# A change to a kernel

A Trainium2 kernel in raw Bass. Each change is traced through the code before it is run; then its result is given, and at the end why.

## The inputs

From the reference program:

~~~python
kernel_name = 'mk_adj_preln_d1_adj_r2_351932'
_drawn_inputs = setup_inputs
def setup_inputs(seed: int=0):
    np.random.seed(seed)
    _w = jnp.asarray
    def _rec_inputs():
        import jax
        import jax.numpy as jnp
        _gk = jax.random.key(seed)
        x = 0.0001732 + 1 * jax.random.normal(jax.random.fold_in(_gk, 1), (5120, 64), jnp.float32)
        _w = (1.0 + jnp.arange(5120, dtype=jnp.float32)) ** (-0.5)
        _w = _w / _w.mean()
        _pij = jnp.clip(0.00078125 * _w[:, None] * _w[None, :], 0.0, 1.0)
        _a = jax.random.uniform(jax.random.fold_in(_gk, 2), (5120, 5120)) < _pij
        _af = _a.astype(jnp.float32)
        _af = _af * jax.random.uniform(jax.random.fold_in(_gk, 3), (5120, 5120), jnp.float32, 0.05, 0.02)
        adj = _af
        return (x, adj)
    x, adj = _rec_inputs()
    def _L0_gnn_setup():
        import jax, jax.numpy as jnp
        import numpy as np
        N_USERS = 2048
        N_ITEMS = 3072
        EMB = 64
        LN_EPS = 1e-05
        key = jax.random.key(seed)
        ks = jax.random.split(key, 10)
        N = N_USERS + N_ITEMS
        ego = jax.random.normal(ks[0], (N, EMB), jnp.float32)
        adj = (jax.random.uniform(ks[1], (N, N), jnp.float32) < 0.01).astype(jnp.float32) * 0.02
        xav = float(np.sqrt(6.0 / (EMB + EMB)))
        W_u = jax.random.uniform(ks[2], (EMB, EMB), jnp.float32, -xav, xav)
        W_i = jax.random.uniform(ks[3], (EMB, EMB), jnp.float32, -xav, xav)
        diag_u = jax.random.uniform(ks[4], (N_USERS,), jnp.float32, 0.99, 1.01)
        diag_i = jax.random.uniform(ks[5], (N_ITEMS,), jnp.float32, 0.99, 1.01)
        par_u = jax.random.uniform(ks[6], (2,), jnp.float32, 0.0, 0.99)
        par_i = jax.random.uniform(ks[7], (2,), jnp.float32, 0.0, 0.99)
        ln_gamma = jnp.ones((EMB,), jnp.float32)
        ln_beta = jnp.zeros((EMB,), jnp.float32)
        return {'ego_embeddings': ego, 'adj': adj, 'W_u': W_u, 'diag_u': diag_u, 'par_u': par_u, 'W_i': W_i, 'diag_i': diag_i, 'par_i': par_i, 'ln_gamma': ln_gamma, 'ln_beta': ln_beta}
    _L0_gnn_all = _L0_gnn_setup()
    _L0_gnn_in = {k: v for k, v in _L0_gnn_all.items() if k in ('W_u', 'diag_u', 'par_u', 'W_i', 'diag_i', 'par_i', 'ln_gamma', 'ln_beta')}
    del _L0_gnn_all
    return {'x': x, 'adj': adj, 'L0_gnn_W_u': _L0_gnn_in['W_u'], 'L0_gnn_diag_u': _L0_gnn_in['diag_u'], 'L0_gnn_par_u': _L0_gnn_in['par_u'], 'L0_gnn_W_i': _L0_gnn_in['W_i'], 'L0_gnn_diag_i': _L0_gnn_in['diag_i'], 'L0_gnn_par_i': _L0_gnn_in['par_i'], 'L0_gnn_ln_gamma': _L0_gnn_in['ln_gamma'], 'L0_gnn_ln_beta': _L0_gnn_in['ln_beta']}
def setup_inputs(seed=0):
    import zlib
    import numpy as np
    out = dict(_drawn_inputs(seed))
    spreads = {'L0_gnn_ln_gamma': (1.0, 0.2), 'L0_gnn_ln_beta': (0.0, 0.1)}
    factors = {'L0_gnn_diag_u': 8.0, 'L0_gnn_W_i': 2.924, 'L0_gnn_diag_i': 8.0}
    for name, (base, spread) in spreads.items():
        noise = np.random.default_rng([zlib.crc32(name.encode()), seed]).standard_normal(out[name].shape)
        drawn = base * np.exp(spread * noise) if base else spread * noise
        out[name] = jnp.asarray(drawn.astype(out[name].dtype))
    for name, factor in factors.items():
        out[name] = (out[name] * factor).astype(out[name].dtype)
    return out
~~~

## The kernel

This version passes the check below.

~~~python
import itertools
from contextlib import ExitStack
import concourse.bass as bass
from concourse import mybir
P = 128
N = 5120
D = 64
N_USERS = 2048
Q = 32
QUADRANTS = P // Q
ROWS = 1024
GROUPS = N // ROWS
GT = ROWS // P
HALF = GT // 2
WIDE = 256
PANELS = N // WIDE
LAST = PANELS - 1
BLOCKS = WIDE // P
STRIPS = WIDE // Q
TURNED = GROUPS - 1
LOADED = GROUPS - 1
TILES = N // P
USER_GROUPS = N_USERS // ROWS
BANK = 512
GAMMA = TILES + 4
SMALL = GAMMA + 2 * D + 2 * P
UNITS = ((0, 4), (4, 8), (8, 16), (16, 24), (24, 32), (32, 40))
LATER = len(UNITS)
PAIRED = 4
WARM = 4
LN_EPS = 1e-5
F32 = mybir.dt.float32
ALU = mybir.AluOpType
ACT = mybir.ActivationFunctionType
AX = mybir.AxisListType
def gnn_layer(nc, x, small, adj_rows, adj_cols, out):
    ctx = ExitStack()
    with ctx:
        def sb(name, shape):
            return ctx.enter_context(nc.sbuf_tensor(name, shape, F32))
        def ps(name, shape):
            return ctx.enter_context(nc.psum_tensor(name, shape, F32))
        def sem(name):
            return ctx.enter_context(nc.semaphore(name))
        natural = sb("natural", [P, 2, GROUPS, GT, WIDE])
        strips = sb("strips", [P, 2, STRIPS, TURNED, GT, Q])
        cols = sb("cols", [P, 2, 2, BLOCKS, BANK])
        xs = sb("xs", [P, TILES, D])
        e = sb("e", [P, TILES, D])
        ident = sb("ident", [P, P])
        centre = sb("centre", [P, P])
        smalls = sb("smalls", [P, SMALL])
        diag_s = smalls[:, 0:TILES]
        par = smalls[:, TILES:TILES + 4].rearrange("p (n v) -> p n v", n=2)
        gamma_s = smalls[:, GAMMA:GAMMA + D]
        beta_s = smalls[:, GAMMA + D:GAMMA + 2 * D]
        wdiag = smalls[:, GAMMA + 2 * D:SMALL].rearrange("p (n c) -> p n c", n=2)
        eps = sb("eps", [P, 1])
        idle = sb("idle", [P, 1])
        centred = sb("centred", [P, HALF, GT, D])
        squares = sb("squares", [P, 2, GT, D])
        scaled = sb("scaled", [P, 2, GT, D])
        h_in = strips[:, 1].rearrange("p c m t i -> p (c m t i)")[:, 0:TILES * D].rearrange("p (t d) -> p t d", d=D)
        total = sb("total", [P, 2, GT])
        var = sb("var", [P, 2, GT])
        rstd = sb("rstd", [P, 2, GT])
        rstd_diag = sb("rstd_diag", [P, 2, GT])
        across = sb("across", [P, 2, BANK])
        h_across = natural[:, 0, 0].rearrange("p t c -> p (t c)").rearrange("p (m k q i) -> p m k q i", m=TURNED,
                                                                            k=HALF, q=QUADRANTS)
        t_high = sb("t_high", [D, WIDE])
        t_sum = sb("t_sum", [D, WIDE])
        t = centred.rearrange("p a (b u) d -> p a b u d", b=BLOCKS)
        h_acc = ps("h_acc", [P, GROUPS, BANK])
        t_acc = ps("t_acc", [P, 2, BANK])
        s_x = [sem(f"s_x{u}") for u in range(LATER)]
        s_small = sem("s_small")
        s_natural = [[sem(f"s_natural{a}{m}") for m in range(GROUPS)] for a in range(2)]
        s_cols = [sem(f"s_cols{a}") for a in range(2)]
        s_eps = sem("s_eps")
        s_idle = sem("s_idle")
        s_zero = sem("s_zero")
        s_ident = sem("s_ident")
        s_centre_part = sem("s_centre_part")
        s_centre = sem("s_centre")
        s_scale = sem("s_scale")
        s_total = sem("s_total")
        s_centred = sem("s_centred")
        s_squares = sem("s_squares")
        s_var = sem("s_var")
        s_std = sem("s_std")
        s_rstd = sem("s_rstd")
        s_rstd_diag = sem("s_rstd_diag")
        s_h = sem("s_h")
        s_turned = sem("s_turned")
        s_positive = sem("s_positive")
        s_dhw = sem("s_dhw")
        s_e_part = sem("s_e_part")
        s_e = sem("s_e")
        s_res_part = sem("s_res_part")
        s_res = sem("s_res")
        s_first = sem("s_first")
        s_strips = sem("s_strips")
        s_t_high = sem("s_t_high")
        s_t_sum = sem("s_t_sum")
        s_t_part = sem("s_t_part")
        s_t = sem("s_t")
        s_loaded_done = sem("s_loaded_done")
        s_strips_done = sem("s_strips_done")
        s_strips_last = sem("s_strips_last")
        s_o_low = sem("s_o_low")
        s_o_high = sem("s_o_high")
        s_o_loaded = sem("s_o_loaded")
        s_o_centred = sem("s_o_centred")
        s_o_gamma = sem("s_o_gamma")
        s_o_scaled = sem("s_o_scaled")
        s_o_added = sem("s_o_added")
        s_o_done = sem("s_o_done")
        s_out = sem("s_out")
        def pairs(eng, pair):
            with eng.Fori(PAIRED // 2, PANELS // 2 - 1) as i:
                pair(2 * i, i)
            pair(LAST - 1, LAST // 2)
        def firsts(g, m):
            return GROUPS * g + m + 1
        def firsts_0(g, m):
            if g == 0:
                return (1, 3, 5, 6, 7)[m]
            return (2, 4, 8, 9, 10)[m]
        def out_bank(m):
            return (t_acc[:, 0], t_acc[:, 1], h_acc[:, 0], h_acc[:, 1], h_acc[:, 2])[m]
        def strips_across(half, q):
            return (h_across[:, 2 * half:2 * half + 2, :, q:q + 2].rearrange("p m k q i -> p q (m k) i"),
                    h_acc[:, q:q + 2, 2 * P * half:2 * P * (half + 1)].rearrange("p q (k i) -> p q k i", i=Q))
        def rows_of(m):
            return slice(GT * m, GT * (m + 1))
        def unit(u):
            return slice(*UNITS[u])
        def of(buffer, u):
            lo, hi = UNITS[u]
            return buffer[:, u % 2, 0:hi - lo]
        def unit_bank(u):
            lo, hi = UNITS[u]
            return h_acc[:, u % GROUPS, 0:(hi - lo) * D]
        def centred_of(u):
            lo, hi = UNITS[u]
            at = lo // GT % HALF
            return centred[:, at, lo % GT:lo % GT + hi - lo]
        def by_tile(v):
            return v.unsqueeze(2).to_broadcast([P, v.shape[1], D])
        block = ctx.enter_context(nc.Block())
        @block.sync
        def _(sp):
            def load_x(u):
                sp.dma_start(xs[:, unit(u), :], x[:, unit(u), :]).then_inc(s_x[u], 16)
            def load_natural(g, m):
                sp.dma_start(natural[:, g % 2, m].rearrange("p t c -> p (t c)"),
                             adj_rows[g, m]).then_inc(s_natural[g % 2][m], 16)
            def load_cols(g):
                sp.dma_start(cols[:, g % 2].rearrange("p s b c -> p (s b c)"),
                             adj_cols[g]).then_inc(s_cols[g % 2], 16)
            load_x(0)
            sp.dma_start(smalls[:], small).then_inc(s_small, 16)
            load_natural(0, 0)
            load_x(3)
            load_natural(1, 0)
            load_x(4)
            load_x(5)
            for m in (1, 2):
                for g in range(2):
                    load_natural(g, m)
            for g in range(2):
                for m in (3, 4):
                    load_natural(g, m)
            load_cols(0)
            for g in range(2, PANELS):
                if g > PAIRED and g % 2 == 0:
                    sp.wait_ge(s_loaded_done, g - 2)
                    load_cols(g - 1)
                for m in range(GROUPS):
                    sp.wait_ge(s_first, firsts_0(g - 2, m) if g < 4 else firsts(g - 2, m))
                    if m < TURNED:
                        sp.wait_ge(s_strips, TURNED * (g - 2) + m + 1)
                    load_natural(g, m)
                if g == 2:
                    load_cols(1)
                if g < PAIRED:
                    sp.wait_ge(s_loaded_done, g - 1)
                    load_cols(g)
                elif g % 2:
                    sp.wait_ge(s_loaded_done, g - 2)
                    load_cols(g - 1)
            sp.wait_ge(s_loaded_done, LAST - 1)
            load_cols(LAST)
            for m in range(GROUPS):
                if m < LOADED:
                    sp.wait_ge(s_o_added, m + 1)
                else:
                    sp.wait_ge(s_o_done, 1)
                sp.dma_start(out[:, rows_of(m), :], xs[:, rows_of(m), :]).then_inc(s_out, 16)
            sp.wait_ge(s_out, 16 * GROUPS)
        @block.gpsimd
        def _(pool):
            nc.gpsimd.memset(eps[:], LN_EPS).then_inc(s_eps, 1)
            nc.gpsimd.memset(scaled[:, 0], 0.0).then_inc(s_idle, 1)
            nc.gpsimd.memset(ident[:], 0.0).then_inc(s_zero, 1)
            pool.wait_ge(s_zero, 1)
            nc.gpsimd.affine_select(out=ident[:], in_=ident[:], compare_op=ALU.not_equal, fill=1.0, base=0,
                                    pattern=[[-1, P]], channel_multiplier=1).then_inc(s_ident, 1)
            nc.gpsimd.memset(centre[:], 0.0).then_inc(s_zero, 1)
            pool.wait_ge(s_small, 16)
            for n, (lo, hi) in enumerate(((0, N_USERS // P), (N_USERS // P, TILES))):
                nc.gpsimd.tensor_scalar(diag_s[:, lo:hi], diag_s[:, lo:hi], par[:, n, 0:1], par[:, n, 1:2],
                                        ALU.mult, ALU.mult).then_inc(s_scale, 1)
            for m in range(GROUPS):
                pool.wait_ge(s_e, LATER)
                nc.gpsimd.tensor_tensor(xs[:, rows_of(m), :], xs[:, rows_of(m), :], h_in[:, rows_of(m), :],
                                        ALU.add).then_inc(s_res_part, 1)
            for m in range(GROUPS):
                pool.wait_ge(s_res_part, m + 1)
                nc.gpsimd.tensor_tensor(xs[:, rows_of(m), :], xs[:, rows_of(m), :],
                                        beta_s.unsqueeze(1).to_broadcast([P, GT, D]),
                                        ALU.add).then_inc(s_res, 1)
            pool.wait_ge(s_zero, 2)
            pool.wait_ge(s_res, GROUPS)
            for d in range(2):
                half = slice(D * d, D * (d + 1))
                nc.gpsimd.memset(centre[half, half], -1.0 / D).then_inc(s_centre_part, 1)
            pool.wait_ge(s_centre_part, 2)
            nc.gpsimd.affine_select(out=centre[:], in_=centre[:], compare_op=ALU.not_equal, fill=1.0 - 1.0 / D,
                                    base=0, pattern=[[-1, P]], channel_multiplier=1).then_inc(s_centre, 1)
            for m in range(LOADED):
                pool.wait_ge(s_o_scaled, m + 1)
                nc.gpsimd.tensor_tensor(xs[:, rows_of(m), :], scaled[:, m % 2], xs[:, rows_of(m), :],
                                        ALU.add).then_inc(s_o_added, 1)
        @block.scalar
        def _(act):
            for u in (1, 2):
                act.dma_start(xs[:, unit(u), :], x[:, unit(u), :]).then_inc(s_x[u], 16)
            act.wait_ge(s_eps, 1)
            nc.scalar.activation(idle[:], eps[:], ACT.Sqrt)
            def square(u):
                act.wait_ge(s_centred, u + 1)
                if u >= 2:
                    act.wait_ge(s_var, u - 1)
                nc.scalar.activation(of(squares, u), centred_of(u), ACT.Square).then_inc(s_squares, 1)
            def std(n, tiles=GT):
                act.wait_ge(s_var, n + 1)
                nc.scalar.activation(var[:, n % 2, 0:tiles], var[:, n % 2, 0:tiles], ACT.Sqrt, bias=eps[:],
                                     scale=1.0 / D).then_inc(s_std, 1)
            def positive(u):
                act.wait_ge(s_turned, u + 1)
                if u >= 2:
                    act.wait_ge(s_dhw, u - 1)
                lo, hi = UNITS[u]
                nc.scalar.activation(across[:, u % 2, 0:(hi - lo) * D], unit_bank(u),
                                     ACT.Relu).then_inc(s_positive, 1)
            def layer_input(u):
                act.wait_ge(s_rstd, u + 1)
                for n, k in enumerate(range(*UNITS[u])):
                    last = nc.scalar.activation(h_in[:, k], centred_of(u)[:, n], ACT.Relu,
                                                scale=rstd[:, u % 2, n:n + 1])
                last.then_inc(s_h, 1)
            def keep_t_high(g, a, done):
                act.wait_ge(s_first, done)
                if not (isinstance(g, int) and g == 0):
                    act.wait_ge(s_t_sum, g)
                nc.scalar.copy(t_high[:], t_acc[D:2 * D, a, 0:WIDE]).then_inc(s_t_high, 1)
            def spread_t(g, a):
                act.wait_ge(s_t_part, g + 1)
                for q in range(1, QUADRANTS):
                    part = t[Q * q:Q * (q + 1), a]
                    nc.scalar.copy(part[:, :, 0:QUADRANTS - q], t[0:Q, a, :, q:QUADRANTS])
                    last = nc.scalar.copy(part[:, :, QUADRANTS - q:QUADRANTS], t[0:Q, a, :, 0:q])
                last.then_inc(s_t, 1)
            def step(g, a, half):
                keep_t_high(g, a, firsts(g, GROUPS - 1))
                spread_t(g, a)
            def pair(g, half):
                for a in range(2):
                    step(g + a, a, half)
            square(0)
            positive(0)
            std(0, 4)
            square(1)
            layer_input(0)
            positive(1)
            std(1, 4)
            square(2)
            positive(2)
            layer_input(1)
            square(3)
            std(2)
            std(3)
            positive(3)
            square(4)
            layer_input(2)
            positive(4)
            std(4)
            layer_input(3)
            square(5)
            positive(5)
            std(5)
            layer_input(4)
            layer_input(5)
            for g in range(2):
                keep_t_high(g, g, firsts_0(g, GROUPS - 1))
                spread_t(g, g)
            for g in range(2, PAIRED):
                step(g, g % 2, g // 2)
            pairs(act, pair)
            def square_out(m):
                n = LATER + m
                act.wait_ge(s_o_centred, m + 1)
                act.wait_ge(s_var, n - 1)
                nc.scalar.activation(squares[:, n % 2], out_bank(m).rearrange("p (k d) -> p k d", d=D),
                                     ACT.Square).then_inc(s_squares, 1)
                std(n)
            act.wait_ge(s_strips_last, 1)
            for half in range(2):
                nc.scalar.copy(*strips_across(half, 0)).then_inc(s_o_low, 1)
            square_out(0)
            square_out(1)
            act.wait_ge(s_loaded_done, PANELS)
            nc.scalar.copy(across[:, 0], h_acc[:, LOADED]).then_inc(s_o_loaded, 1)
            for m in range(2, GROUPS):
                square_out(m)
        @block.vector
        def _(dve):
            def row_sums(u):
                dve.wait_ge(s_x[u], 16)
                nc.vector.tensor_reduce(of(total, u), xs[:, unit(u), :], AX.X, ALU.add).then_inc(s_total, 1)
            def centre_rows(u):
                dve.wait_ge(s_total, u + 1)
                if u == LATER - 1:
                    dve.wait_ge(s_h, 2)
                nc.vector.scalar_tensor_tensor(centred_of(u), by_tile(of(total, u)), -1.0 / D, xs[:, unit(u), :],
                                               ALU.mult, ALU.add).then_inc(s_centred, 1)
            def sum_squares(n, tiles=GT):
                dve.wait_ge(s_squares, n + 1)
                nc.vector.tensor_reduce(var[:, n % 2, 0:tiles], squares[:, n % 2, 0:tiles], AX.X,
                                        ALU.add).then_inc(s_var, 1)
            def inverse_deviation(n, tiles=GT):
                dve.wait_ge(s_std, n + 1)
                if 2 <= n < LATER:
                    dve.wait_ge(s_h, n - 1)
                nc.vector.reciprocal(rstd[:, n % 2, 0:tiles], var[:, n % 2, 0:tiles]).then_inc(s_rstd, 1)
                dve.wait_ge(s_rstd, n + 1)
                return by_tile(rstd[:, n % 2, 0:tiles])
            def scale_by_diag(u):
                if u == 0:
                    dve.wait_ge(s_scale, 2)
                nc.vector.tensor_tensor(of(rstd_diag, u), of(rstd, u), diag_s[:, unit(u)],
                                        ALU.mult).then_inc(s_rstd_diag, 1)
            def embed_part(u):
                dve.wait_ge(s_rstd_diag, u + 1)
                dve.wait_ge(s_dhw, u + 1)
                nc.vector.tensor_tensor(e[:, unit(u), :], unit_bank(u).rearrange("p (k d) -> p k d", d=D),
                                        by_tile(of(rstd_diag, u)), ALU.mult).then_inc(s_e_part, 1)
            def embed(u):
                dve.wait_ge(s_e_part, u + 1)
                dve.wait_ge(s_h, u + 1)
                nc.vector.tensor_tensor(e[:, unit(u), :], e[:, unit(u), :], h_in[:, unit(u), :],
                                        ALU.add).then_inc(s_e, 1)
            def turn_strips(g, a, half, m):
                dve.wait_ge(s_natural[a][m], 16 * (half + 1))
                if isinstance(g, int) and g == 1 and m == 0:
                    dve.wait_ge(s_res_part, GROUPS)
                if not (isinstance(g, int) and g < 2):
                    dve.wait_ge(s_strips_done, g - 1)
                nc.vector.transpose(strips[:, a, :, m].rearrange("p c t i -> p t c i"),
                                    natural[:, a, m].rearrange("p t (c j) -> p t c j", j=Q)).then_inc(s_strips, 1)
            def keep_t(g, a):
                dve.wait_ge(s_t_high, g + 1)
                if not (isinstance(g, int) and g == 0):
                    dve.wait_ge(s_t_part, g)
                nc.vector.tensor_tensor(t_sum[:], t_acc[0:D, a, 0:WIDE], t_high[:], ALU.add).then_inc(s_t_sum, 1)
                dve.wait_ge(s_t_sum, g + 1)
                if a == 1 and not (isinstance(g, int) and g < PAIRED):
                    dve.wait_ge(s_loaded_done, g - 1)
                for d in range(D // Q):
                    last = nc.vector.transpose(t[0:Q, a, :, :, Q * d:Q * (d + 1)],
                                               t_sum[Q * d:Q * (d + 1), :].rearrange("p (b u j) -> p b u j", b=BLOCKS,
                                                                                     j=Q))
                last.then_inc(s_t_part, 1)
            def step(g, a, half):
                for m in range(TURNED):
                    turn_strips(g, a, half, m)
                keep_t(g, a)
            def pair(g, half):
                for a in range(2):
                    for m in range(TURNED):
                        turn_strips(g + a, a, half, m)
                for a in range(2):
                    keep_t(g + a, a)
            def deviation(u):
                inverse_deviation(u, UNITS[u][1] - UNITS[u][0])
            row_sums(0)
            centre_rows(0)
            row_sums(1)
            sum_squares(0, 4)
            centre_rows(1)
            deviation(0)
            row_sums(2)
            sum_squares(1, 4)
            scale_by_diag(0)
            centre_rows(2)
            embed_part(0)
            deviation(1)
            embed(0)
            row_sums(3)
            centre_rows(3)
            scale_by_diag(1)
            sum_squares(2)
            sum_squares(3)
            embed_part(1)
            embed(1)
            row_sums(4)
            centre_rows(4)
            deviation(2)
            scale_by_diag(2)
            deviation(3)
            embed_part(2)
            row_sums(5)
            sum_squares(4)
            embed(2)
            scale_by_diag(3)
            centre_rows(5)
            deviation(4)
            embed_part(3)
            scale_by_diag(4)
            embed(3)
            sum_squares(5)
            turn_strips(0, 0, 0, 0)
            deviation(5)
            embed_part(4)
            scale_by_diag(5)
            embed(4)
            embed_part(5)
            embed(5)
            turn_strips(0, 0, 0, 1)
            keep_t(0, 0)
            turn_strips(0, 0, 0, 2)
            turn_strips(0, 0, 0, 3)
            for m in range(TURNED):
                turn_strips(1, 1, 0, m)
            keep_t(1, 1)
            for g in range(2, PAIRED):
                step(g, g % 2, g // 2)
            pairs(dve, pair)
            dve.wait_ge(s_strips_last, 1)
            for half in range(2):
                nc.vector.tensor_copy(*strips_across(half, 2)).then_inc(s_o_high, 1)
            gamma_rows = gamma_s.unsqueeze(1).to_broadcast([P, GT, D])
            for m in range(GROUPS):
                sum_squares(LATER + m)
                if m >= 2:
                    dve.wait_ge(s_o_added, m - 1)
                nc.vector.tensor_tensor(scaled[:, m % 2], out_bank(m).rearrange("p (k d) -> p k d", d=D),
                                        gamma_rows, ALU.mult).then_inc(s_o_gamma, 1)
                r = inverse_deviation(LATER + m)
                dve.wait_ge(s_o_gamma, m + 1)
                nc.vector.tensor_tensor(scaled[:, m % 2], scaled[:, m % 2], r, ALU.mult).then_inc(s_o_scaled, 1)
            dve.wait_ge(s_o_scaled, GROUPS)
            dve.wait_ge(s_res, GROUPS)
            nc.vector.tensor_tensor(xs[:, rows_of(LOADED), :], scaled[:, LOADED % 2], xs[:, rows_of(LOADED), :],
                                    ALU.add).then_inc(s_o_done, 1)
        @block.tensor
        def _(pe):
            def warm(rounds):
                for _ in range(rounds):
                    for s in range(2):
                        nc.tensor.matmul(t_acc[D * s:D * (s + 1), 1, 0:WIDE], scaled[:, 0, 0, :],
                                         scaled[:, 0, 0:HALF, :], start=True, stop=True)
            def turn_unit(u):
                if u == 0:
                    pe.wait_ge(s_ident, 1)
                pe.wait_ge(s_centred, u + 1)
                if u >= GROUPS:
                    pe.wait_ge(s_e_part, u - GROUPS + 1)
                lo, hi = UNITS[u]
                for b in range((hi - lo) // 2):
                    last = nc.tensor.transpose(unit_bank(u)[:, P * b:P * (b + 1)],
                                               centred_of(u)[:, 2 * b:2 * b + 2, :].rearrange("p k d -> p (k d)"),
                                               ident[:])
                last.then_inc(s_turned, 1)
            def weights(u):
                if u == 0:
                    pe.wait_ge(s_small, 16)
                pe.wait_ge(s_positive, u + 1)
                lo, hi = UNITS[u]
                for b in range((hi - lo) // 2):
                    last = nc.tensor.matmul(unit_bank(u)[:, P * b:P * (b + 1)], across[:, u % 2, P * b:P * (b + 1)],
                                            wdiag[:, int(lo >= N_USERS // P)], start=True, stop=True)
                last.then_inc(s_dhw, 1)
            def first(g, a, half, m, ks=range(HALF)):
                if ks[0] == 0:
                    pe.wait_ge(s_natural[a][m], 16 * (half + 1))
                if m == 0 and not (isinstance(g, int) and g < 2):
                    pe.wait_ge(s_t_sum, g - 1)
                for k in ks:
                    for s in range(2):
                        last = nc.tensor.matmul(t_acc[D * s:D * (s + 1), a, 0:WIDE], e[:, GT * m + 2 * k + s, :],
                                                natural[:, a, m, HALF * s + k],
                                                start=(m == 0 and k == 0),
                                                stop=(m == GROUPS - 1 and k == HALF - 1))
                if ks[-1] == HALF - 1:
                    last.then_inc(s_first, 1)
            def second_loaded(g, a, half):
                pe.wait_ge(s_cols[a], 16 * (half + 1))
                pe.wait_ge(s_t, g + 1)
                for b in range(BLOCKS):
                    for s in range(2):
                        last = nc.tensor.matmul(h_acc[D * s:D * (s + 1), LOADED], t[:, a, b, 0, :], cols[:, a, s, b],
                                                start=(isinstance(g, int) and g == 0 and b == 0),
                                                stop=(isinstance(g, int) and g == LAST and b == BLOCKS - 1),
                                                skip_group_check=True)
                last.then_inc(s_loaded_done, 1)
            def second_strips(g, a):
                pe.wait_ge(s_strips, TURNED * (g + 1))
                pe.wait_ge(s_t, g + 1)
                for b, u in itertools.product(range(BLOCKS), range(QUADRANTS)):
                    for q in range(QUADRANTS):
                        part = slice(Q * q, Q * (q + 1))
                        c = QUADRANTS * b + (q + u) % QUADRANTS
                        for s in range(2):
                            rows = strips[part, a, c, :, HALF * s:HALF * (s + 1)].rearrange("p m k i -> p m (k i)")
                            last = nc.tensor.matmul(h_acc[D * s:D * (s + 1), q],
                                                    t[part, a, b, u, :], rows,
                                                    start=(isinstance(g, int) and g == 0 and b == 0 and u == 0),
                                                    stop=(isinstance(g, int) and g == LAST and b == BLOCKS - 1
                                                          and u == QUADRANTS - 1),
                                                    skip_group_check=True)
                return last
            def step(g, a, half):
                for m in range(GROUPS):
                    first(g, a, half, m)
                second_loaded(g - 1, 1 - a, half - 1 + a)
                second_strips(g - 1, 1 - a).then_inc(s_strips_done, 1)
            def both_first(g, half):
                for a in range(2):
                    for m in range(GROUPS):
                        first(g + a, a, half, m)
            def pair(g, half):
                both_first(g, half)
                second_loaded(g, 0, half)
                for a in range(2):
                    second_strips(g + a, a).then_inc(s_strips_done, 1)
                second_loaded(g + 1, 1, half)
            def out_turn(m):
                if m == 0:
                    pe.wait_ge(s_centre, 1)
                    pe.wait_ge(s_t_sum, PANELS)
                if m == LOADED:
                    pe.wait_ge(s_o_loaded, 1)
                else:
                    half = 0 if m < 2 else 1
                    pe.wait_ge(s_o_low, half + 1)
                    pe.wait_ge(s_o_high, half + 1)
                for k in range(HALF):
                    part = across[:, 0, P * k:P * (k + 1)] if m == LOADED else h_across[:, m, k].rearrange(
                        "p q i -> p (q i)")
                    last = nc.tensor.matmul(out_bank(m)[:, P * k:P * (k + 1)], part, centre[:], start=True, stop=True)
                last.then_inc(s_o_centred, 1)
            pe.wait_ge(s_idle, 1)
            warm(WARM)
            turn_unit(0)
            turn_unit(1)
            weights(0)
            turn_unit(2)
            weights(1)
            weights(2)
            pe.wait_ge(s_e, 1)
            first(0, 0, 0, 0, range(2))
            turn_unit(3)
            first(1, 1, 0, 0, range(2))
            turn_unit(4)
            weights(3)
            pe.wait_ge(s_e, 2)
            first(0, 0, 0, 0, range(2, HALF))
            first(1, 1, 0, 0, range(2, HALF))
            pe.wait_ge(s_e, 3)
            first(0, 0, 0, 1)
            turn_unit(5)
            first(1, 1, 0, 1)
            weights(4)
            weights(5)
            for m in (2, 3, 4):
                pe.wait_ge(s_e, m + 2)
                first(0, 0, 0, m)
            for m in (2, 3, 4):
                first(1, 1, 0, m)
            second_loaded(0, 0, 0)
            second_strips(0, 0).then_inc(s_strips_done, 1)
            for g in range(2, PAIRED):
                step(g, g % 2, g // 2)
            second_strips(PAIRED - 1, 1).then_inc(s_strips_done, 1)
            second_loaded(PAIRED - 1, 1, PAIRED // 2 - 1)
            with pe.Fori(PAIRED // 2, PANELS // 2 - 1) as i:
                pair(2 * i, i)
            both_first(LAST - 1, LAST // 2)
            second_strips(LAST - 1, 0).then_inc(s_strips_done, 1)
            second_strips(LAST, 1).then_inc(s_strips_last, 1)
            second_loaded(LAST - 1, 0, LAST // 2)
            out_turn(0)
            out_turn(1)
            second_loaded(LAST, 1, LAST // 2)
            for m in range(2, GROUPS):
                out_turn(m)
def kernel(x, adj, L0_gnn_W_u, L0_gnn_diag_u, L0_gnn_par_u, L0_gnn_W_i, L0_gnn_diag_i, L0_gnn_par_i,
           L0_gnn_ln_gamma, L0_gnn_ln_beta):
    import concourse.bacc as bacc
    import numpy as np
    from concourse.bass_utils import run_bass_kernel_spmd
    def tiles(v):
        v = np.asarray(v)
        v = np.moveaxis(v.reshape(GROUPS, 2, HALF, P, *v.shape[1:]), (3, 0, 2, 1), (0, 1, 2, 3))
        return np.ascontiguousarray(v).reshape(P, TILES, *v.shape[4:])
    by_rows = np.asarray(adj).reshape(GROUPS, GT, P, PANELS, WIDE)
    by_cols = np.asarray(adj)[ROWS * LOADED:].reshape(2, BANK, PANELS, BLOCKS, P)
    small = np.zeros((P, SMALL), np.float32)
    small[:, 0:TILES] = tiles(np.concatenate([np.asarray(L0_gnn_diag_u), np.asarray(L0_gnn_diag_i)]))
    for n, (w, v) in enumerate(((L0_gnn_W_u, L0_gnn_par_u), (L0_gnn_W_i, L0_gnn_par_i))):
        small[:, TILES + 2 * n:TILES + 2 * (n + 1)] = np.asarray(v)
        for d in range(2):
            at = GAMMA + 2 * D + P * n + D * d
            small[D * d:D * (d + 1), at:at + D] = np.asarray(w)
    small[:, GAMMA:GAMMA + D] = np.asarray(L0_gnn_ln_gamma)
    small[:, GAMMA + D:GAMMA + 2 * D] = np.asarray(L0_gnn_ln_beta)
    arrays = {
        "x": tiles(x),
        "small": small,
        "adj_rows": np.ascontiguousarray(by_rows.transpose(3, 0, 2, 1, 4)).reshape(PANELS, GROUPS, P, GT * WIDE),
        "adj_cols": np.ascontiguousarray(by_cols.transpose(2, 4, 0, 3, 1)).reshape(PANELS, P, 2 * BLOCKS * BANK),
    }
    nc = bacc.Bacc("TRN2", target_bir_lowering=False, num_devices=1)
    ins = [nc.dram_tensor(name, a.shape, F32, kind="ExternalInput").ap() for name, a in arrays.items()]
    out = nc.dram_tensor("out", (P, TILES, D), F32, kind="ExternalOutput").ap()
    gnn_layer(nc, *ins, out)
    got = run_bass_kernel_spmd(nc, [arrays], core_ids=[0]).results[0]["out"]
    got = np.moveaxis(np.asarray(got).reshape(P, GROUPS, HALF, 2, D), (1, 3, 2, 0), (0, 1, 2, 3))
    return np.ascontiguousarray(got).reshape(N, D)
~~~

## The check

Each version is built for the chip and then run in the instruction-level simulator with its race detector on. The run must end, and the outputs must be finite and agree with the reference within bounds. A version can fail by a data race, a semaphore race, a deadlock, NaN or inf, wrong values, a read of memory that it has not written, or a refusal by the build. The simulator fills memory that was never written with NaN and refuses most reads of bytes that still belong to an earlier tile.

## Change 1, to the kernel above

~~~diff
--- before.py
+++ after.py
@@ -23,7 +23,7 @@
 USER_GROUPS = N_USERS // ROWS
 BANK = 512
 GAMMA = TILES + 4
-SMALL = GAMMA + 2 * D + 2 * P
+SMALL = GAMMA + 2 * D + 1 + 2 * P
 UNITS = ((0, 4), (4, 8), (8, 16), (16, 24), (24, 32), (32, 40))
 LATER = len(UNITS)
 PAIRED = 4
@@ -33,7 +33,7 @@
 ALU = mybir.AluOpType
 ACT = mybir.ActivationFunctionType
 AX = mybir.AxisListType
-def gnn_layer(nc, x, small, adj_rows, adj_cols, out):
+def gnn_layer(nc, x, small, adj_rows, adj_cols, adj_last, out):
     ctx = ExitStack()
     with ctx:
         def sb(name, shape):
@@ -48,13 +48,14 @@
         xs = sb("xs", [P, TILES, D])
         e = sb("e", [P, TILES, D])
         ident = sb("ident", [P, P])
-        centre = sb("centre", [P, P])
+        ones = sb("ones", [P, 2])
         smalls = sb("smalls", [P, SMALL])
         diag_s = smalls[:, 0:TILES]
         par = smalls[:, TILES:TILES + 4].rearrange("p (n v) -> p n v", n=2)
         gamma_s = smalls[:, GAMMA:GAMMA + D]
         beta_s = smalls[:, GAMMA + D:GAMMA + 2 * D]
-        wdiag = smalls[:, GAMMA + 2 * D:SMALL].rearrange("p (n c) -> p n c", n=2)
+        gamma_d = smalls[:, GAMMA + 2 * D:GAMMA + 2 * D + 1]
+        wdiag = smalls[:, GAMMA + 2 * D + 1:SMALL].rearrange("p (n c) -> p n c", n=2)
         eps = sb("eps", [P, 1])
         idle = sb("idle", [P, 1])
         centred = sb("centred", [P, HALF, GT, D])
@@ -66,8 +67,10 @@
         rstd = sb("rstd", [P, 2, GT])
         rstd_diag = sb("rstd_diag", [P, 2, GT])
         across = sb("across", [P, 2, BANK])
-        h_across = natural[:, 0, 0].rearrange("p t c -> p (t c)").rearrange("p (m k q i) -> p m k q i", m=TURNED,
+        last_cols = natural[:, 0].rearrange("p m t c -> p m (t c)").rearrange("p m (s b c) -> p m s b c", s=2, b=BLOCKS)
+        h_across = natural[:, 1, 0].rearrange("p t c -> p (t c)").rearrange("p (m k q i) -> p m k q i", m=TURNED,
                                                                             k=HALF, q=QUADRANTS)
+        t_total = sb("t_total", [Q, STRIPS])
         t_high = sb("t_high", [D, WIDE])
         t_sum = sb("t_sum", [D, WIDE])
         t = centred.rearrange("p a (b u) d -> p a b u d", b=BLOCKS)
@@ -81,8 +84,8 @@
         s_idle = sem("s_idle")
         s_zero = sem("s_zero")
         s_ident = sem("s_ident")
-        s_centre_part = sem("s_centre_part")
-        s_centre = sem("s_centre")
+        s_ones_zero = sem("s_ones_zero")
+        s_ones = sem("s_ones")
         s_scale = sem("s_scale")
         s_total = sem("s_total")
         s_centred = sem("s_centred")
@@ -103,6 +106,8 @@
         s_strips = sem("s_strips")
         s_t_high = sem("s_t_high")
         s_t_sum = sem("s_t_sum")
+        s_t_turned = sem("s_t_turned")
+        s_t_total = sem("s_t_total")
         s_t_part = sem("s_t_part")
         s_t = sem("s_t")
         s_loaded_done = sem("s_loaded_done")
@@ -110,9 +115,14 @@
         s_strips_last = sem("s_strips_last")
         s_o_low = sem("s_o_low")
         s_o_high = sem("s_o_high")
-        s_o_loaded = sem("s_o_loaded")
-        s_o_centred = sem("s_o_centred")
+        s_o_part = sem("s_o_part")
+        s_o_sum = sem("s_o_sum")
+        s_o_turned = sem("s_o_turned")
         s_o_gamma = sem("s_o_gamma")
+        s_o_pool_gamma = sem("s_o_pool_gamma")
+        s_last_square = sem("s_last_square")
+        s_last_copy = sem("s_last_copy")
+        s_last_var = sem("s_last_var")
         s_o_scaled = sem("s_o_scaled")
         s_o_added = sem("s_o_added")
         s_o_done = sem("s_o_done")
@@ -127,8 +137,10 @@
             if g == 0:
                 return (1, 3, 5, 6, 7)[m]
             return (2, 4, 8, 9, 10)[m]
+        def part_bank(m):
+            return (t_acc[:, 0], t_acc[:, 1], h_acc[:, 0], h_acc[:, 1])[m]
         def out_bank(m):
-            return (t_acc[:, 0], t_acc[:, 1], h_acc[:, 0], h_acc[:, 1], h_acc[:, 2])[m]
+            return (h_acc[:, 2], h_acc[:, 3], t_acc[:, 0], t_acc[:, 1], h_acc[:, 0])[m]
         def strips_across(half, q):
             return (h_across[:, 2 * half:2 * half + 2, :, q:q + 2].rearrange("p m k q i -> p q (m k) i"),
                     h_acc[:, q:q + 2, 2 * P * half:2 * P * (half + 1)].rearrange("p q (k i) -> p q k i", i=Q))
@@ -190,6 +202,11 @@
                 elif g % 2:
                     sp.wait_ge(s_loaded_done, g - 2)
                     load_cols(g - 1)
+            for m in range(TURNED):
+                sp.wait_ge(s_first, firsts(LAST - 1, m))
+                sp.wait_ge(s_strips, TURNED * (LAST - 1) + m + 1)
+                sp.dma_start(natural[:, 0, m].rearrange("p t c -> p (t c)"),
+                             adj_last[m]).then_inc(s_natural[0][m], 16)
             sp.wait_ge(s_loaded_done, LAST - 1)
             load_cols(LAST)
             for m in range(GROUPS):
@@ -207,7 +224,7 @@
             pool.wait_ge(s_zero, 1)
             nc.gpsimd.affine_select(out=ident[:], in_=ident[:], compare_op=ALU.not_equal, fill=1.0, base=0,
                                     pattern=[[-1, P]], channel_multiplier=1).then_inc(s_ident, 1)
-            nc.gpsimd.memset(centre[:], 0.0).then_inc(s_zero, 1)
+            nc.gpsimd.memset(ones[:], 0.0).then_inc(s_ones_zero, 1)
             pool.wait_ge(s_small, 16)
             for n, (lo, hi) in enumerate(((0, N_USERS // P), (N_USERS // P, TILES))):
                 nc.gpsimd.tensor_scalar(diag_s[:, lo:hi], diag_s[:, lo:hi], par[:, n, 0:1], par[:, n, 1:2],
@@ -221,16 +238,17 @@
                 nc.gpsimd.tensor_tensor(xs[:, rows_of(m), :], xs[:, rows_of(m), :],
                                         beta_s.unsqueeze(1).to_broadcast([P, GT, D]),
                                         ALU.add).then_inc(s_res, 1)
-            pool.wait_ge(s_zero, 2)
+            pool.wait_ge(s_ones_zero, 1)
             pool.wait_ge(s_res, GROUPS)
             for d in range(2):
-                half = slice(D * d, D * (d + 1))
-                nc.gpsimd.memset(centre[half, half], -1.0 / D).then_inc(s_centre_part, 1)
-            pool.wait_ge(s_centre_part, 2)
-            nc.gpsimd.affine_select(out=centre[:], in_=centre[:], compare_op=ALU.not_equal, fill=1.0 - 1.0 / D,
-                                    base=0, pattern=[[-1, P]], channel_multiplier=1).then_inc(s_centre, 1)
+                nc.gpsimd.memset(ones[D * d:D * (d + 1), d:d + 1], 1.0).then_inc(s_ones, 1)
+            pool.wait_ge(s_ones, 2)
             for m in range(LOADED):
                 pool.wait_ge(s_o_scaled, m + 1)
+                if m % 2 == 0:
+                    nc.gpsimd.tensor_tensor(scaled[:, 0], scaled[:, 0], gamma_s.unsqueeze(1).to_broadcast([P, GT, D]),
+                                            ALU.mult).then_inc(s_o_pool_gamma, 1)
+                    pool.wait_ge(s_o_pool_gamma, m // 2 + 1)
                 nc.gpsimd.tensor_tensor(xs[:, rows_of(m), :], scaled[:, m % 2], xs[:, rows_of(m), :],
                                         ALU.add).then_inc(s_o_added, 1)
         @block.scalar
@@ -311,7 +329,7 @@
             pairs(act, pair)
             def square_out(m):
                 n = LATER + m
-                act.wait_ge(s_o_centred, m + 1)
+                act.wait_ge(s_o_turned, m + 1)
                 act.wait_ge(s_var, n - 1)
                 nc.scalar.activation(squares[:, n % 2], out_bank(m).rearrange("p (k d) -> p k d", d=D),
                                      ACT.Square).then_inc(s_squares, 1)
@@ -319,12 +337,12 @@
             act.wait_ge(s_strips_last, 1)
             for half in range(2):
                 nc.scalar.copy(*strips_across(half, 0)).then_inc(s_o_low, 1)
-            square_out(0)
-            square_out(1)
+            for m in range(TURNED):
+                square_out(m)
             act.wait_ge(s_loaded_done, PANELS)
-            nc.scalar.copy(across[:, 0], h_acc[:, LOADED]).then_inc(s_o_loaded, 1)
-            for m in range(2, GROUPS):
-                square_out(m)
+            nc.scalar.activation(across[:, 1], h_acc[:, LOADED], ACT.Square).then_inc(s_last_square, 1)
+            act.wait_ge(s_last_var, 1)
+            nc.scalar.activation(var[:, 0], h_acc[:, 1, 0:GT], ACT.Sqrt, bias=eps[:], scale=1.0 / D).then_inc(s_std, 1)
         @block.vector
         def _(dve):
             def row_sums(u):
@@ -382,7 +400,13 @@
                     last = nc.vector.transpose(t[0:Q, a, :, :, Q * d:Q * (d + 1)],
                                                t_sum[Q * d:Q * (d + 1), :].rearrange("p (b u j) -> p b u j", b=BLOCKS,
                                                                                      j=Q))
-                last.then_inc(s_t_part, 1)
+                last.then_inc(s_t_turned, 1)
+                rows = t[0:Q, a].rearrange("p b u d -> p (b u) d")
+                dve.wait_ge(s_t_turned, g + 1)
+                nc.vector.tensor_reduce(t_total[:], rows, AX.X, ALU.add).then_inc(s_t_total, 1)
+                dve.wait_ge(s_t_total, g + 1)
+                nc.vector.scalar_tensor_tensor(rows, t_total[:].unsqueeze(2).to_broadcast([Q, STRIPS, D]), -1.0 / D,
+                                               rows, ALU.mult, ALU.add).then_inc(s_t_part, 1)
             def step(g, a, half):
                 for m in range(TURNED):
                     turn_strips(g, a, half, m)
@@ -447,20 +471,49 @@
             keep_t(1, 1)
             for g in range(2, PAIRED):
                 step(g, g % 2, g // 2)
-            pairs(dve, pair)
+            with dve.Fori(PAIRED // 2, PANELS // 2 - 1) as i:
+                pair(2 * i, i)
+            for m in range(TURNED):
+                turn_strips(LAST - 1, 0, LAST // 2, m)
+            keep_t(LAST - 1, 0)
+            keep_t(LAST, 1)
             dve.wait_ge(s_strips_last, 1)
             for half in range(2):
                 nc.vector.tensor_copy(*strips_across(half, 2)).then_inc(s_o_high, 1)
             gamma_rows = gamma_s.unsqueeze(1).to_broadcast([P, GT, D])
-            for m in range(GROUPS):
-                sum_squares(LATER + m)
+            def out_sum(m):
+                half = m // 2
+                dve.wait_ge(s_o_part, m + 1)
+                dve.wait_ge(s_o_low, half + 1)
+                dve.wait_ge(s_o_high, half + 1)
+                rows = h_across[:, m].rearrange("p k q i -> p (k q i)")
+                nc.vector.tensor_tensor(rows, part_bank(m), rows, ALU.add).then_inc(s_o_sum, 1)
+            def out_scale(m):
+                turned = out_bank(m).rearrange("p (k d) -> p k d", d=D)
+                if m < LOADED:
+                    sum_squares(LATER + m)
                 if m >= 2:
                     dve.wait_ge(s_o_added, m - 1)
-                nc.vector.tensor_tensor(scaled[:, m % 2], out_bank(m).rearrange("p (k d) -> p k d", d=D),
-                                        gamma_rows, ALU.mult).then_inc(s_o_gamma, 1)
+                if m % 2 == 1:
+                    nc.vector.tensor_tensor(scaled[:, 1], turned, gamma_rows, ALU.mult).then_inc(s_o_gamma, 1)
                 r = inverse_deviation(LATER + m)
-                dve.wait_ge(s_o_gamma, m + 1)
-                nc.vector.tensor_tensor(scaled[:, m % 2], scaled[:, m % 2], r, ALU.mult).then_inc(s_o_scaled, 1)
+                if m % 2 == 1:
+                    dve.wait_ge(s_o_gamma, m // 2 + 1)
+                    turned = scaled[:, 1]
+                if m == LOADED:
+                    dve.wait_ge(s_o_turned, m + 1)
+                nc.vector.tensor_tensor(scaled[:, m % 2], turned, r, ALU.mult).then_inc(s_o_scaled, 1)
+            out_sum(0)
+            out_sum(1)
+            out_scale(0)
+            out_sum(2)
+            out_scale(1)
+            out_sum(3)
+            out_scale(2)
+            out_scale(3)
+            dve.wait_ge(s_last_square, 1)
+            nc.vector.tensor_scalar(across[:, 0], h_acc[:, LOADED], gamma_d, None, ALU.mult).then_inc(s_last_copy, 1)
+            out_scale(LOADED)
             dve.wait_ge(s_o_scaled, GROUPS)
             dve.wait_ge(s_res, GROUPS)
             nc.vector.tensor_tensor(xs[:, rows_of(LOADED), :], scaled[:, LOADED % 2], xs[:, rows_of(LOADED), :],
@@ -547,21 +600,38 @@
                 for a in range(2):
                     second_strips(g + a, a).then_inc(s_strips_done, 1)
                 second_loaded(g + 1, 1, half)
+            def last_columns(m):
+                pe.wait_ge(s_natural[0][m], 16 * (PANELS // 2 + 1))
+                if m == 0:
+                    pe.wait_ge(s_t_sum, PANELS)
+                    pe.wait_ge(s_t, PANELS)
+                if m == 2:
+                    pe.wait_ge(s_o_low, 2)
+                    pe.wait_ge(s_o_high, 2)
+                for b in range(BLOCKS):
+                    for s in range(2):
+                        last = nc.tensor.matmul(part_bank(m)[D * s:D * (s + 1)], t[:, 1, b, 0, :], last_cols[:, m, s, b],
+                                                start=(b == 0), stop=(b == BLOCKS - 1))
+                last.then_inc(s_o_part, 1)
             def out_turn(m):
-                if m == 0:
-                    pe.wait_ge(s_centre, 1)
-                    pe.wait_ge(s_t_sum, PANELS)
                 if m == LOADED:
-                    pe.wait_ge(s_o_loaded, 1)
+                    pe.wait_ge(s_last_copy, 1)
+                    pe.wait_ge(s_o_sum, TURNED)
                 else:
-                    half = 0 if m < 2 else 1
-                    pe.wait_ge(s_o_low, half + 1)
-                    pe.wait_ge(s_o_high, half + 1)
+                    pe.wait_ge(s_o_sum, m + 1)
                 for k in range(HALF):
                     part = across[:, 0, P * k:P * (k + 1)] if m == LOADED else h_across[:, m, k].rearrange(
                         "p q i -> p (q i)")
-                    last = nc.tensor.matmul(out_bank(m)[:, P * k:P * (k + 1)], part, centre[:], start=True, stop=True)
-                last.then_inc(s_o_centred, 1)
+                    last = nc.tensor.transpose(out_bank(m)[:, P * k:P * (k + 1)], part, ident[:])
+                last.then_inc(s_o_turned, 1)
+            def last_var():
+                pe.wait_ge(s_ones, 2)
+                pe.wait_ge(s_o_sum, TURNED)
+                pe.wait_ge(s_last_square, 1)
+                for k in range(HALF):
+                    last = nc.tensor.matmul(h_acc[:, 1, 2 * k:2 * k + 2], across[:, 1, P * k:P * (k + 1)], ones[:],
+                                            start=True, stop=True)
+                last.then_inc(s_last_var, 1)
             pe.wait_ge(s_idle, 1)
             warm(WARM)
             turn_unit(0)
@@ -599,14 +669,19 @@
             with pe.Fori(PAIRED // 2, PANELS // 2 - 1) as i:
                 pair(2 * i, i)
             both_first(LAST - 1, LAST // 2)
-            second_strips(LAST - 1, 0).then_inc(s_strips_done, 1)
-            second_strips(LAST, 1).then_inc(s_strips_last, 1)
+            second_strips(LAST - 1, 0).then_inc(s_strips_last, 1)
+            last_columns(0)
+            last_columns(1)
+            out_turn(0)
+            last_columns(2)
+            out_turn(1)
+            last_columns(3)
+            out_turn(2)
             second_loaded(LAST - 1, 0, LAST // 2)
-            out_turn(0)
-            out_turn(1)
+            out_turn(3)
             second_loaded(LAST, 1, LAST // 2)
-            for m in range(2, GROUPS):
-                out_turn(m)
+            last_var()
+            out_turn(LOADED)
 def kernel(x, adj, L0_gnn_W_u, L0_gnn_diag_u, L0_gnn_par_u, L0_gnn_W_i, L0_gnn_diag_i, L0_gnn_par_i,
            L0_gnn_ln_gamma, L0_gnn_ln_beta):
     import concourse.bacc as bacc
@@ -623,15 +698,18 @@
     for n, (w, v) in enumerate(((L0_gnn_W_u, L0_gnn_par_u), (L0_gnn_W_i, L0_gnn_par_i))):
         small[:, TILES + 2 * n:TILES + 2 * (n + 1)] = np.asarray(v)
         for d in range(2):
-            at = GAMMA + 2 * D + P * n + D * d
+            at = GAMMA + 2 * D + 1 + P * n + D * d
             small[D * d:D * (d + 1), at:at + D] = np.asarray(w)
     small[:, GAMMA:GAMMA + D] = np.asarray(L0_gnn_ln_gamma)
     small[:, GAMMA + D:GAMMA + 2 * D] = np.asarray(L0_gnn_ln_beta)
+    small[:, GAMMA + 2 * D] = np.tile(np.asarray(L0_gnn_ln_gamma), 2)
+    last = np.asarray(adj)[:ROWS * TURNED, WIDE * LAST:].reshape(TURNED, 2, BANK, BLOCKS, P)
     arrays = {
         "x": tiles(x),
         "small": small,
         "adj_rows": np.ascontiguousarray(by_rows.transpose(3, 0, 2, 1, 4)).reshape(PANELS, GROUPS, P, GT * WIDE),
         "adj_cols": np.ascontiguousarray(by_cols.transpose(2, 4, 0, 3, 1)).reshape(PANELS, P, 2 * BLOCKS * BANK),
+        "adj_last": np.ascontiguousarray(last.transpose(0, 4, 1, 3, 2)).reshape(TURNED, P, 2 * BLOCKS * BANK),
     }
     nc = bacc.Bacc("TRN2", target_bir_lowering=False, num_devices=1)
     ins = [nc.dram_tensor(name, a.shape, F32, kind="ExternalInput").ap() for name, a in arrays.items()]
~~~

### Trace

1. The diff in order:
   - `SMALL` grows by one for `gamma_d`, and `wdiag` shifts by one.
   - `centre` becomes `ones` [P,2].
   - `last_cols` views `natural[:, 0]`, `h_across` moves to `natural[:, 1, 0]`, and `t_total` is new.
   - The semaphores are renamed and added. `part_bank` is new and `out_bank` is changed.
   - SP adds four `adj_last` loads. Pool builds `ones` and applies gamma for even m.
   - ACT squares four groups and then group 4 before its turn.
   - DVE centres `t`, drops `turn_strips(LAST)`, and adds `out_sum` and `out_scale`.
   - PE drops `second_strips(LAST)` and adds `last_columns` and `last_var`. `out_turn` becomes a transpose.
   - The host packs `gamma_d` and `adj_last`.

2. Host layout. `wdiag` and the host's `at` both shift by 1. `last` has axes (m,s,c,b,p), and `transpose(0, 4, 1, 3, 2)` gives (m,p,s,b,c). `last_cols` splits 2048 into s=2, b=2, c=512, which is the same order. Column c is adjacency row 1024m+512s+c. In the strips path, the row is 1024m+128(4s+k)+32q+i, so c = (k q i), as in `h_across`. The sum is of matching elements.

3. Does the new load overwrite live `natural[:, 0, m]`? It waits for `s_first` >= 90+m+1, which is `first(18, 0, .., m)`, and `s_strips` >= 72+m+1, which is `turn_strips(18, ..., m)`. Those are both readers. Ten even panels give 160 on `s_natural[0][m]`, and the extra load gives 176 = 16*(10+1), the value in `last_columns`. The earlier 160 is consumed before the load issues, so no increments mix.

4. Strip counts. DVE now performs 19 panels, so `s_strips` ends at 76, and `second_strips(18, 0)` waits for 76. `s_strips_done` ends at 18, and the last `turn_strips(18)` waits for 17. No waiter asks for 19.

5. Centring in `keep_t`. The two transposes finish before `s_t_turned` reaches g+1, and the reduction writes `t_total` [32,8]. The `s_t_total` wait precedes the in-place update, and only that update increments `s_t_part`, so `spread_t` copies centred values. Is `t_total` overwritten early? The next `keep_t` waits for `s_t_part` >= g first. At g=0, 1, 2 the targets are 1, 2, 3, and at g=19 they are 20. Both SBUF inputs start at partition 0. Subtracting the mean over d of t commutes with the adjacency product, so h comes out centred.

6. Is `t[:, 1]` rewritten while panel 17 reads it? `keep_t(19, 1)` waits for `s_loaded_done` >= 18, which counts panels 0..17. Its `s_t_high` wait follows `first(19)`, later on PE than `second_strips(17)`. Panel 18 uses `t[:, 0]`, which nobody writes again, so the postponed `second_loaded(18)` is sound.

7. `h_across` in `natural[:, 1, 0]`: its last reader is `first(19, 1, .., 0)`, issued before `second_strips(18)`, whose completion raises `s_strips_last`. The Trainium skill's TensorE page states that matmuls complete in program order. ACT and DVE wait on that semaphore.

8. PSUM banks, walked in PE order:
   - `last_columns(0)` and `(1)` write t_acc 0 and 1 after `s_t_sum` >= 20, so both panels' sums have been read.
   - `out_turn(0)` writes h_acc 2 with only `s_o_sum` >= 1. DVE's second high copy still reads h_acc 2 and 3, and PE has not yet waited for `s_o_high` 2. Is this ordered? That copy precedes `out_sum(0)` on the VectorE queue, a strict FIFO by the skill's ScalarE/VectorE queue description, and the increment comes from the later instruction. The copy is therefore finished.
   - `last_columns(2)` and `(3)` write h_acc 0 and 1 after both low copies.
   - `out_turn(1)` writes h_acc 3 after sum 2. `out_turn(2)` writes t_acc 0 after sum 3, and `out_turn(3)` writes t_acc 1 after sum 4.
   - `last_var` writes h_acc 1 after sum 4, and `out_turn(4)` writes h_acc 0 after sum 4. Each has lost its reader.

9. ACT against DVE in one bank. ACT squares `out_bank(m)`, and DVE reads it only after `sum_squares`, which waits for `s_squares`. For h_acc 4, DVE waits for `s_last_square`. ACT's read of h_acc 1 follows `s_last_var`, and no DVE access to it remains.

10. The strips' `stop` needs g == LAST, but the last call is now g = 18, so the strips group in banks h_acc 0..3 never receives a stop. These matmuls carry `skip_group_check=True`. The skill's PSUM page says that `last_mm` behaves as 0 and that a synchronised read in mid-group is allowed. The data is complete. `last_columns(2)` starts with `start=True` over 64 partitions, two whole quadrants, for each s, so stale bits are cleared. How the simulator books the unclosed group is not printed.

11. Group 4's variance. `ones` has column 0 on partitions 0-63 and column 1 on 64-127, with zeros elsewhere, so output column 2k+s is the sum over d for tile 2k+s. `var[:, 0]` was last read by reciprocal 8. Can ACT overwrite it too soon? `std(9)` made ACT wait for `s_var` >= 10, an increment after reciprocal 8 on DVE. `s_std` reaches 6+4+1 = 11, as `inverse_deviation(10)` asks.

12. Gamma. m=0,2: Pool multiplies and waits for 1, 2. m=1,3: DVE multiplies with `s_o_gamma` 1, 2. m=4: `gamma_d` is applied per partition before the transpose. Each group gets gamma once. `scaled` reuse waits for `s_o_added` >= m-1, giving 1, 2 and 3 for m=2, 3 and 4. Pool touches SBUF only.

13. Cycles. PE reaches sums in the order 1, 2, 3, 4. DVE runs sum 0, sum 1, scale 0, sum 2, scale 1, sum 3, scale 2, scale 3. Scale 0 needs turn 0, which needs `s_o_sum` >= 1 only, that is sum 0. Sum 2 needs `last_columns(2)`, which follows turn 0. Scale 1 needs turn 1, and sum 3 needs `last_columns(3)`, issued after turn 1. ACT's `s_last_square` needs `second_loaded(19)`, which follows turn 3. `load_cols(19)`'s own wait needs loads 0..17 only, and it stands on SP behind the `adj_last` loads and their waits of step 3. The tail closes.

14. `t_total` adds 32 data bytes while `centre` gives back about 500, so SBUF shrinks. In all out-stage tensor operations at most one tensor input is in PSUM.

15. The riskiest new access is `out_turn(0)` into h_acc 2, closed by DVE order before `s_o_sum`. The remaining doubt is the strips group left without a stop, which the skip flag covers. The forecast is that the version passes.

Verdict before the run: it passes the check (chance of passing: 80 in 100).

### Result

The version passed the check. It also gave the right result on a Trainium2 chip.

## Why change 1 passed

A near version failed with a data race:

~~~text
RaceCondition: Serialization hazard (Pool instruction with Q7 core 0 writing SBUF partitions 64-79 then Pool instruction with Q7 core 4 writing SBUF partitions 64-79): the earlier instruction is Pool instruction #24 and engine Pool is only synchronized with Pool instructions through #22 when the current instruction issues; two Q7 cores both reading, or both writing, the same 16 SBUF partitions at the same time can corrupt data and hang the Pool engine (seen on trn2 hardware). Make the Pool engine wait for the earlier instruction's completion before it issues the current one.
Earlier instruction:
[cut]
~~~

From that version to this one:

~~~diff
--- before.py
+++ after.py
@@ -243,4 +243,5 @@
             for d in range(2):
                 nc.gpsimd.memset(ones[D * d:D * (d + 1), d:d + 1], 1.0).then_inc(s_ones, 1)
+            pool.wait_ge(s_ones, 2)
             for m in range(LOADED):
                 pool.wait_ge(s_o_scaled, m + 1)
~~~

The place most easily broken is the Pool queue just after the `ones` memsets. The d=1 memset, `ones[D * d:D * (d + 1), d:d + 1]`, starts at partition 64. By the settled core map, Q7 core 0 therefore writes partitions 64-79. The first compute instruction of the output loop multiplies `scaled[:, 0]` by gamma. It starts at partition 0, so core 4 writes 64-79.

The loop's own wait, `pool.wait_ge(s_o_scaled, m + 1)`, comes from VectorE. `out_scale(0)` depends on nothing that waits for `s_ones`; only `last_var` on PE waits for it, much later. Without more, the two Pool instructions are unordered.

`pool.wait_ge(s_ones, 2)` makes Pool wait for both memsets first. The near version lacks only that line, and its message names core 0, then core 4, both writing 64-79. The d=1 memset is the only Pool instruction printed that starts at 64, and the gamma multiply is the next Pool compute instruction after it. The rule comes from the message: two cores must not both write the same 16 partitions at once, even in different tensors. The GPSIMD page agrees that program order is no barrier between cores.

In the kernel before the change, `pool.wait_ge(s_centre_part, 2)` stood after the same kind of memsets. On the other side, `pool.wait_ge(s_res, GROUPS)` orders the d=1 memset after the beta additions.

The trace in hindsight. The forecast was right, but the trace never tested the hazard that the near version shows. Step 12 covered Pool's gamma work with "Pool touches SBUF only" and did not compare the start partitions of neighbouring Pool instructions. Step 15 named `out_turn(0)` into h_acc 2 as riskiest. Steps 3 to 13 did close the data, PSUM, semaphore and cycle risks, and the recounted values hold: 176 on `s_natural[0][m]`, 76 on `s_strips`, 18 on `s_strips_done`, 11 on `s_std`. The result settles the doubt of steps 10 and 15: the strips group without a stop is accepted by the build and the simulator, and the chip run gave right values. It also shows that the checker accepts the VectorE order used in step 8.

To carry over. When a Pool instruction starting at a partition other than 0 is followed by one starting at 0, check which Q7 core serves each 16 partitions in both and that Pool waits for the first to complete, even when the tensors differ and another engine's semaphore is waited on between them.
